# A change to a kernel

A Trainium2 kernel in Tile for eight cores. Each change is traced through the code before it is run; then its result is given, and at the end why.

## The inputs

From the reference program:

~~~python
kernel_name = 'mk_macaron_d1_jaxref_r4_0318c1'
_drawn_inputs = setup_float32
def setup_float32(seed: int=0):
    np.random.seed(seed)
    _w = jnp.asarray
    def _L0_attn_setup():
        import jax, jax.numpy as jnp
        import numpy as np
        NUM_HEADS = 16
        ROPE_BASE = 10000.0
        QK_GAIN_INIT = 12.0
        EPS = 1e-06
        ROPE_MASK = jnp.asarray(np.tile([1.0, 0.0], NUM_HEADS // 2), dtype=jnp.float32)
        def _rope_cos_sin(seqlen, head_dim, dtype):
            half = head_dim // 2
            inv_freq = ROPE_BASE ** (-jnp.arange(0, half, dtype=jnp.float32) / half)
            theta = jnp.arange(seqlen, dtype=jnp.float32)[:, None] * inv_freq[None, :]
            return (jnp.cos(theta).astype(dtype), jnp.sin(theta).astype(dtype))
        def _apply_rope(t, cos, sin):
            d2 = t.shape[-1] // 2
            t1, t2 = (t[..., :d2], t[..., d2:])
            c = cos[None, :, None, :]
            s = sin[None, :, None, :]
            return jnp.concatenate([t1 * c - t2 * s, t1 * s + t2 * c], axis=-1)
        def _unit_norm(t):
            return t * jax.lax.rsqrt(jnp.sum(t * t, axis=-1, keepdims=True) + EPS)
        key = jax.random.key(0)
        k0, k1, k2 = jax.random.split(key, 3)
        B, S, Dm = (2, 512, 512)
        x = jax.random.normal(k0, (B, S, Dm), dtype=jnp.float32)
        w_qkv = jax.random.normal(k1, (Dm, 3 * Dm), dtype=jnp.float32) * Dm ** (-0.5)
        w_out = jax.random.normal(k2, (Dm, Dm), dtype=jnp.float32) * Dm ** (-0.5)
        q_gain = jnp.full((NUM_HEADS,), QK_GAIN_INIT, dtype=jnp.float32)
        return {'x': x, 'w_qkv': w_qkv, 'w_out': w_out, 'q_gain': q_gain}
    _L0_attn_in = _L0_attn_setup()
    def _L0_ffn_setup():
        import jax, jax.numpy as jnp
        import numpy as np
        DIM_IN = 512
        DIM_HIDDEN = 2048
        key = jax.random.key(0)
        k_x, k_g, k_u, k_d = jax.random.split(key, 4)
        s_in = 1.0 / np.sqrt(DIM_IN)
        s_hid = 1.0 / np.sqrt(DIM_HIDDEN)
        x = jax.random.normal(k_x, (4, 512, DIM_IN), dtype=jnp.float32)
        w_gate = jax.random.uniform(k_g, (DIM_HIDDEN, DIM_IN), jnp.float32, -s_in, s_in)
        w_up = jax.random.uniform(k_u, (DIM_HIDDEN, DIM_IN), jnp.float32, -s_in, s_in)
        w_down = jax.random.uniform(k_d, (DIM_IN, DIM_HIDDEN), jnp.float32, -s_hid, s_hid)
        return {'x': x, 'w_gate': w_gate, 'w_up': w_up, 'w_down': w_down}
    _L0_ffn_in = _L0_ffn_setup()
    _d = {'L0_attn_x': _L0_attn_in['x'], 'L0_attn_w_qkv': _L0_attn_in['w_qkv'], 'L0_attn_w_out': _L0_attn_in['w_out'], 'L0_attn_q_gain': _L0_attn_in['q_gain'], 'L0_ffn_w_gate': _L0_ffn_in['w_gate'], 'L0_ffn_w_up': _L0_ffn_in['w_up'], 'L0_ffn_w_down': _L0_ffn_in['w_down']}
    _x0 = _d['L0_attn_x']
    _d['L0_attn_x'] = jax.random.normal(jax.random.fold_in(jax.random.key(0), 1), (8, 512, 512), dtype=_x0.dtype)
    del _x0
    return _d
def setup_float32(seed=0):
    import zlib
    import numpy as np
    out = dict(_drawn_inputs(seed))
    spreads = {'L0_attn_q_gain': (12.0, 0.2)}
    factors = {}
    for name, (base, spread) in spreads.items():
        noise = np.random.default_rng([zlib.crc32(name.encode()), seed]).standard_normal(out[name].shape)
        drawn = base * np.exp(spread * noise) if base else spread * noise
        out[name] = jnp.asarray(drawn.astype(out[name].dtype))
    for name, factor in factors.items():
        out[name] = (out[name] * factor).astype(out[name].dtype)
    return out
def setup_inputs():
    return {k: jnp.asarray(v).astype(jnp.bfloat16) for k, v in setup_float32(0).items()}
~~~

## The kernel

This version passes the check below.

~~~python
import numpy as np
import ml_dtypes
import concourse.bass as bass
from concourse import mybir
BF = mybir.dt.bfloat16
F32 = mybir.dt.float32
I32 = mybir.dt.int32
ACT = mybir.ActivationFunctionType
ALU = mybir.AluOpType
AX = mybir.AxisListType
NH, D, S, DM, DH = 16, 32, 512, 512, 2048
def input_shard_spec():
    return {"L0_attn_x": (("core_a", "core_b", "hbm"), None, None)}
def _tables():
    half = D // 2
    inv = (10000.0 ** (-np.arange(half, dtype=np.float32) / np.float32(half))).astype(np.float32)
    th = np.arange(S, dtype=np.float32)[:, None] * inv[None, :]
    c, s = np.cos(th), np.sin(th)
    tab = np.concatenate([c, c, -s, s], axis=1).astype(np.float32)
    tab = tab.reshape(4, 128, 64).transpose(1, 0, 2)
    return np.ascontiguousarray(tab.astype(ml_dtypes.bfloat16))
def kernel(tc, ins, outs):
    nc = tc.nc
    out = outs[0]
    x = ins["L0_attn_x"]
    v, act, pe, gp = nc.vector, nc.scalar, nc.tensor, nc.gpsimd
    ident_d = nc.inline_tensor(np.eye(128, dtype=np.float32).astype(ml_dtypes.bfloat16))
    rope_d = nc.inline_tensor(_tables())
    with tc.sbuf_pool(name="const", bufs=1) as cp, tc.sbuf_pool(name="work", bufs=2) as wp, \
         tc.psum_pool(name="pffn", bufs=3) as pffn, tc.psum_pool(name="pst", bufs=1) as pst, \
         tc.psum_pool(name="pmm", bufs=2) as pmm, tc.psum_pool(name="pat", bufs=1) as pat:
        xs = cp.tile([128, 4, DM], BF, name="xs")
        for hf in range(2):
            nc.sync.dma_start(out=xs[:, 2 * hf:2 * hf + 2, :],
                              in_=x[0, 256 * hf:256 * hf + 256, :].rearrange("(t p) d -> p t d", p=128))
        ident = cp.tile([128, 128], BF, name="ident")
        nc.scalar.dma_start(out=ident[:], in_=ident_d[:, :])
        rope = cp.tile([128, 4, 64], BF, name="rope")
        nc.scalar.dma_start(out=rope[:], in_=rope_d[:, :, :])
        gain = cp.tile([128, NH], BF, name="gain")
        nc.scalar.dma_start(out=gain[:], in_=ins["L0_attn_q_gain"][None, :].to_broadcast([128, NH]))
        wg = [cp.tile([128, 4, 512], BF, name=f"wg{c}") for c in range(4)]
        wu = [cp.tile([128, 4, 512], BF, name=f"wu{c}") for c in range(4)]
        for c in range(4):
            for w, src in ((wg, "L0_ffn_w_gate"), (wu, "L0_ffn_w_up")):
                nc.sync.dma_start_transpose(out=w[c][:], in_=ins[src][512 * c:512 * c + 512, :])
        wd = [cp.tile([128, 4, 512], BF, name=f"wd{c}") for c in range(4)]
        for c in range(4):
            nc.sync.dma_start_transpose(out=wd[c][:], in_=ins["L0_ffn_w_down"][:, 512 * c:512 * c + 512])
        wqkv = cp.tile([128, 4, 3 * DM], BF, name="wqkv")
        nc.sync.dma_start(out=wqkv[:], in_=ins["L0_attn_w_qkv"].rearrange("(k p) n -> p k n", p=128))
        wo = cp.tile([128, 4, DM], BF, name="wo")
        nc.sync.dma_start(out=wo[:], in_=ins["L0_attn_w_out"].rearrange("(k p) n -> p k n", p=128))
        vaug = cp.tile([128, 4, NH, 33], BF, name="vaug")
        gp.memset(vaug[:], 1.0)
        qT = cp.tile([128, 4, S], BF, name="qT")
        kT = cp.tile([128, 4, S], BF, name="kT")
        x1 = cp.tile([128, 4, DM], F32, name="x1")
        x2 = cp.tile([128, 4, DM], F32, name="x2")
        mine = [cp.tile([128, DM], BF, name=f"mine{b}") for b in range(4)]
        every = [cp.tile([128, 8, DM], BF, name=f"every{b}") for b in range(4)]
        nhalf = cp.tile([128, 1], F32, name="nhalf")
        gp.memset(nhalf[:], -0.5)
        def ln(src, b, nm, pool=None):
            st = wp.tile([128, 6], F32, name="st")
            mv = wp.tile([128, 2], F32, name="mv")
            rs = wp.tile([128, 1], F32, name="rs")
            v.bn_stats(st[:], src[:, b, :])
            v.bn_aggr(mv[:], st[:])
            gp.tensor_scalar(rs[:], mv[:, 1:2], 1e-5, 1.0, op0=ALU.add, op1=ALU.mult)
            gp.tensor_tensor(rs[:], rs[:], nhalf[:], ALU.pow)
            xn = wp.tile([128, DM], BF, name="xn")
            v.tensor_scalar(xn[:], src[:, b, :], mv[:, 0:1], rs[:], op0=ALU.subtract, op1=ALU.mult)
            yield
            ps = (pool or pmm).tile([128, 4, 128], BF, name="tp", tag="mm")
            for k in range(4):
                pe.transpose(ps[:, k, :], xn[:, 128 * k:128 * k + 128], ident[:])
            act.copy(nm, ps[:])
            yield
        def ffn(xnT, blocks, silu, store):
            n = 128 * len(blocks)
            m = 512 // n
            gT = wp.tile([128, 16, n], BF, name=f"gT{n}")
            for j in range(16 // m):
                pg = pffn.tile([128, m, n], F32, name="pg", tag="f")
                pu = pffn.tile([128, m, n], F32, name="pu", tag="f")
                for w, p in ((wg, pg), (wu, pu)):
                    for i in range(m):
                        hb = m * j + i
                        for k in range(4):
                            pe.matmul(p[:, i, :], w[hb // 4][:, k, 128 * (hb % 4):128 * (hb % 4) + 128], xnT[:, k, :],
                                      start=k == 0, stop=k == 3)
                    if w is wg:
                        yield
                sg = wp.tile([128, m, n], BF, name="sg")
                if silu:
                    act.activation(sg[:], pg[:], ACT.Silu)
                    v.tensor_tensor(gT[:, m * j:m * j + m, :], sg[:], pu[:], ALU.mult)
                else:
                    act.activation(sg[:], pg[:], ACT.Tanh, scale=0.5)
                    sh = wp.tile([128, m, n], BF, name="sh")
                    v.scalar_tensor_tensor(sh[:], sg[:], 1.0, pg[:], op0=ALU.add, op1=ALU.mult)
                    v.tensor_tensor(gT[:, m * j:m * j + m, :], sh[:], pu[:], ALU.mult)
                yield
            for i, b in enumerate(blocks):
                pd = pffn.tile([128, DM], F32, name="pd", tag="f")
                for hb in range(16):
                    pe.matmul(pd[:], gT[:, hb, 128 * i:128 * i + 128], wd[hb // 4][:, hb % 4, :],
                              start=hb == 0, stop=hb == 15)
                    if hb % 4 == 3 and hb != 15:
                        yield
                store(b, pd, 0.5 if silu else 0.25)
                yield
        def store1(b, pd, sc):
            v.scalar_tensor_tensor(x1[:, b, :], pd[:], sc, xs[:, b, :], op0=ALU.mult, op1=ALU.add)
        def store2(b, pd, sc):
            v.scalar_tensor_tensor(mine[b][:], pd[:], sc, x2[:, b, :], op0=ALU.mult, op1=ALU.add)
        def qkv(b):
            xnT = wp.tile([128, 4, 128], BF, name="xnTa")
            yield from ln(x1, b, xnT[:])
            pqk = []
            for c in (2, 0, 1):
                p = pmm.tile([128, DM], F32, name="pq", tag="mm")
                for k in range(4):
                    pe.matmul(p[:], xnT[:, k, :], wqkv[:, k, 512 * c:512 * c + 512], start=k == 0, stop=k == 3)
                pqk.append(p)
                if c == 2:
                    act.copy(vaug[:, b, :, 0:32], p[:].rearrange("p (h d) -> p h d", h=NH))
            pqk = pqk[1:]
            sq = wp.tile([128, 2, DM], F32, name="sq")
            for c in range(2):
                act.activation(sq[:, c, :], pqk[c][:], ACT.Square)
            ss = wp.tile([128, 32], F32, name="ss")
            v.tensor_reduce(ss[:], sq[:].rearrange("p c (h d) -> p (c h) d", d=D), axis=AX.X, op=ALU.add)
            yield
            xe = wp.tile([128, 32], F32, name="xe")
            y = wp.tile([128, 32], F32, name="y")
            w = wp.tile([128, 32], F32, name="w")
            v.tensor_scalar(xe[:], ss[:], 1e-6, None, op0=ALU.add)
            v.tensor_scalar(y[:].bitcast(I32), xe[:].bitcast(I32), -0.5, 1597463007.0, op0=ALU.mult, op1=ALU.add)
            for _ in range(2):
                gp.tensor_tensor(w[:], y[:], y[:], ALU.mult)
                gp.tensor_tensor(w[:], w[:], xe[:], ALU.mult)
                gp.tensor_scalar(w[:], w[:], -0.5, 1.5, op0=ALU.mult, op1=ALU.add)
                gp.tensor_tensor(y[:], y[:], w[:], ALU.mult)
            gp.tensor_tensor(y[:, 0:16], y[:, 0:16], gain[:], ALU.mult)
            qk = wp.tile([128, 32, D], BF, name="qk")
            for c in range(2):
                v.tensor_tensor(qk[:, 16 * c:16 * c + 16, :], pqk[c][:].rearrange("p (h d) -> p h d", h=NH),
                                y[:, 16 * c:16 * c + 16].unsqueeze(2).to_broadcast([128, 16, D]), ALU.mult)
            yield
            ev = qk[:].rearrange("p (e o) d -> p e o d", o=2)[:, :, 0, :]
            ra = wp.tile([128, 16, D], BF, name="ra")
            rb = wp.tile([128, 16, D], BF, name="rb")
            cc = rope[:, b, 0:32].unsqueeze(1).to_broadcast([128, 16, 32])
            s1 = rope[:, b, 32:48].unsqueeze(1).to_broadcast([128, 16, 16])
            s2 = rope[:, b, 48:64].unsqueeze(1).to_broadcast([128, 16, 16])
            gp.tensor_tensor(rb[:, :, 0:16], ev[:, :, 16:32], s1, ALU.mult)
            v.tensor_tensor(rb[:, :, 16:32], ev[:, :, 0:16], s2, ALU.mult)
            v.tensor_tensor(ra[:], ev, cc, ALU.mult)
            v.tensor_tensor(ev, ra[:], rb[:], ALU.add)
            yield
            pt = pmm.tile([128, 8, 128], BF, name="pt", tag="mm")
            for g in range(8):
                pe.transpose(pt[:, g, :], qk[:, 4 * g:4 * g + 4, :].rearrange("p h d -> p (h d)"), ident[:])
            yield
            v.tensor_copy(qT[:, :, 128 * b:128 * b + 128], pt[:, 0:4, :])
            act.copy(kT[:, :, 128 * b:128 * b + 128], pt[:, 4:8, :])
            yield
        def attn(b):
            ng = 4 // (b + 1)
            w = 128 * (b + 1)
            yn = wp.tile([128, DM], BF, name="yn")
            py, last = [None, None], [None, None]
            def pv(gs, rp, pT):
                for gi, g in enumerate(gs):
                    for hh in range(2):
                        h = 4 * g + 2 * rp + hh
                        hg = h // 8
                        if py[hg] is None:
                            py[hg] = pat.tile([128, 8, 33], F32, name="py", tag="mm")
                        for t in range(b + 1):
                            c0 = gi * w + 128 * t
                            m = pe.matmul(py[hg][:, h - 8 * hg, :], pT[:, hh, c0:c0 + 128], vaug[:, t, h, :],
                                          start=t == 0, stop=t == b)
                            if last[hg] is not None:
                                tc.add_manual_dep(m.ins, last[hg].ins.name, mybir.DependencyInfo(
                                    mybir.DependencyClass.NoSync, mybir.DependencyReason.DATA), reason="bank order")
                            last[hg] = m
                            done[hg] += 1
                for hg in range(2):
                    if done[hg] == 8 * (b + 1):
                        done[hg] = 0
                        rc = wp.tile([128, 8], F32, name="rc")
                        v.reciprocal(rc[:], py[hg][:, :, 32])
                        v.tensor_tensor(yn[:, 256 * hg:256 * hg + 256].rearrange("p (h d) -> p h d", d=D),
                                        py[hg][:, :, 0:32], rc[:].unsqueeze(2).to_broadcast([128, 8, D]), ALU.mult)
            done = [0, 0]
            gsets = [list(range(g0, min(g0 + ng, 4))) for g0 in range(0, 4, ng)]
            prev = None
            for gs in gsets:
                for rp in range(2):
                    st = pst.tile([128, 2, 512], F32, name="st")
                    pT = wp.tile([128, 2, 512], BF, name="pT", bufs=4)
                    for gi, g in enumerate(gs):
                        for t in range(b + 1):
                            for hh in range(2):
                                r = 64 * rp + 32 * hh
                                c0 = gi * w + 128 * t
                                pe.matmul(st[:, hh, c0:c0 + 128], kT[r:r + 32, g, 128 * t:128 * t + 128],
                                          qT[r:r + 32, g, 128 * b:128 * b + 128], start=True, stop=True)
                    nn = len(gs) * w
                    act.activation(pT[:, :, 0:nn], st[:, :, 0:nn], ACT.Exp)
                    dg = pT[:, :, 0:nn].rearrange("p h (g c) -> p h g c", c=w)[:, :, :, 128 * b:128 * b + 128]
                    gp.affine_select(out=dg, in_=dg, pattern=[[0, 2], [0, len(gs)], [1, 128]],
                                     compare_op=ALU.is_ge, fill=0.0, base=0, channel_multiplier=-1)
                    yield
                    if prev is not None:
                        pv(*prev)
                        yield
                    prev = (gs, rp, pT)
            pv(*prev)
            yield
            pt = pat.tile([128, 4, 128], BF, name="pty", tag="mm")
            for g in range(4):
                pe.transpose(pt[:, g, :], yn[:, 128 * g:128 * g + 128], ident[:])
            yT = wp.tile([128, 4, 128], BF, name="yT")
            act.copy(yT[:], pt[:])
            yield
            po = pat.tile([128, DM], F32, name="po", tag="mm")
            for k in range(4):
                pe.matmul(po[:], yT[:, k, :], wo[:, k, :], start=k == 0, stop=k == 3)
            v.tensor_tensor(x2[:, b, :], po[:], x1[:, b, :], ALU.add)
            yield
        def run(g):
            for _ in g:
                pass
        xf = [cp.tile([128, 4, 128], BF, name=f"xf{b}") for b in range(4)]
        def tail(b):
            yield from attn(b)
            yield from ln(x2, b, xf[b][:], pat)
        def both(*gs):
            gs = list(gs)
            while gs:
                for g in list(gs):
                    if next(g, "end") == "end":
                        gs.remove(g)
                    else:
                        yield
        def weave(m, nm, f, nf):
            fi = 0
            for mi in range(1000):
                with tc.high_priority(4000):
                    if next(m, "end") == "end":
                        break
                while fi < (mi + 1) * nf // nm:
                    if next(f, "end") == "end":
                        break
                    fi += 1
            run(f)
        xA = cp.tile([128, 4, 256], BF, name="xA")
        xB = [cp.tile([128, 4, 128], BF, name=f"xB{i}") for i in range(2)]
        for b in range(2):
            run(ln(xs, b, xA[:, :, 128 * b:128 * b + 128]))
        run(ffn(xA, [0, 1], True, store1))
        for b in range(2):
            run(ln(xs, 2 + b, xB[b][:]))
        def first():
            yield from qkv(0)
            yield from both(tail(0), qkv(1))
        weave(first(), 24, ffn(xB[0], [2], False, store1), 12)
        weave(both(tail(1), qkv(2)), 21, ffn(xB[1], [3], False, store1), 12)
        with tc.collective(replica_groups=[list(range(8))], shared_outs=[e[:] for e in every], sems=4) as cc:
            def store2g(b, pd, sc):
                store2(b, pd, sc)
                cc.remote_dma_broadcast_einops(every[b][:], mine[b][:], remote_sem=cc.sems[b], repeat="R p f -> S p R f")
            weave(both(tail(2), qkv(3)), 28, ffn(xf[0], [0], False, store2g), 12)
            weave(tail(3), 21, ffn(xf[1], [1], False, store2g), 12)
            run(ffn(xf[2], [2], False, store2g))
            run(ffn(xf[3], [3], True, store2g))
            for b in range(4):
                cc.wait_inc(cc.sems[b], 16, acquire=[every[b][:]])
                nc.sync.dma_start(out=out[:, 128 * b:128 * b + 128, :].rearrange("r p f -> p r f"), in_=every[b][:])
~~~

## The check

Each version is built for the chip and then run in the instruction-level simulator with its race detector on. The run must end, and the outputs must be finite and agree with the reference within bounds. A version can fail by a data race, a semaphore race, a deadlock, NaN or inf, wrong values, a read of memory that it has not written, or a refusal by the build. The simulator fills memory that was never written with NaN and refuses most reads of bytes that still belong to an earlier tile. Tile gives a tile its slot at its first write; tiles of one tag take their slots in the order in which the code first writes them, while other ready work may be reordered; a deadlock over slots is found when the kernel is built.

## Change 1, to the kernel above

~~~diff
--- before.py
+++ after.py
@@ -27,7 +27,7 @@
     ident_d = nc.inline_tensor(np.eye(128, dtype=np.float32).astype(ml_dtypes.bfloat16))
     rope_d = nc.inline_tensor(_tables())
     with tc.sbuf_pool(name="const", bufs=1) as cp, tc.sbuf_pool(name="work", bufs=2) as wp, \
-         tc.psum_pool(name="pffn", bufs=3) as pffn, tc.psum_pool(name="pst", bufs=1) as pst, \
+         tc.psum_pool(name="pffn", bufs=3) as pffn, tc.psum_pool(name="pst", bufs=2) as pst, \
          tc.psum_pool(name="pmm", bufs=2) as pmm, tc.psum_pool(name="pat", bufs=1) as pat:
         xs = cp.tile([128, 4, DM], BF, name="xs")
         for hf in range(2):
@@ -53,7 +53,9 @@
         nc.sync.dma_start(out=wo[:], in_=ins["L0_attn_w_out"].rearrange("(k p) n -> p k n", p=128))
         vaug = cp.tile([128, 4, NH, 33], BF, name="vaug")
         gp.memset(vaug[:], 1.0)
-        qT = cp.tile([128, 4, S], BF, name="qT")
+        qz = [cp.tile([128, 4, 4, 128], BF, name=f"qz{i}") for i in range(2)]
+        for i in range(2):
+            gp.memset(qz[i][:], 0.0)
         kT = cp.tile([128, 4, S], BF, name="kT")
         x1 = cp.tile([128, 4, DM], F32, name="x1")
         x2 = cp.tile([128, 4, DM], F32, name="x2")
@@ -80,7 +82,7 @@
         def ffn(xnT, blocks, silu, store):
             n = 128 * len(blocks)
             m = 512 // n
-            gT = wp.tile([128, 16, n], BF, name=f"gT{n}")
+            gT = wp.tile([128, 16, n], BF, name=f"gT{n}", bufs=1 if n == 256 else 2)
             for j in range(16 // m):
                 pg = pffn.tile([128, m, n], F32, name="pg", tag="f")
                 pu = pffn.tile([128, m, n], F32, name="pu", tag="f")
@@ -127,99 +129,93 @@
                 if c == 2:
                     act.copy(vaug[:, b, :, 0:32], p[:].rearrange("p (h d) -> p h d", h=NH))
             pqk = pqk[1:]
-            sq = wp.tile([128, 2, DM], F32, name="sq")
-            for c in range(2):
-                act.activation(sq[:, c, :], pqk[c][:], ACT.Square)
+            raw = wp.tile([128, 32, D], BF, name="raw")
+            sq = wp.tile([128, 32, D], F32, name="sq", bufs=1)
             ss = wp.tile([128, 32], F32, name="ss")
-            v.tensor_reduce(ss[:], sq[:].rearrange("p c (h d) -> p (c h) d", d=D), axis=AX.X, op=ALU.add)
-            yield
-            xe = wp.tile([128, 32], F32, name="xe")
-            y = wp.tile([128, 32], F32, name="y")
-            w = wp.tile([128, 32], F32, name="w")
-            v.tensor_scalar(xe[:], ss[:], 1e-6, None, op0=ALU.add)
-            v.tensor_scalar(y[:].bitcast(I32), xe[:].bitcast(I32), -0.5, 1597463007.0, op0=ALU.mult, op1=ALU.add)
-            for _ in range(2):
-                gp.tensor_tensor(w[:], y[:], y[:], ALU.mult)
-                gp.tensor_tensor(w[:], w[:], xe[:], ALU.mult)
-                gp.tensor_scalar(w[:], w[:], -0.5, 1.5, op0=ALU.mult, op1=ALU.add)
-                gp.tensor_tensor(y[:], y[:], w[:], ALU.mult)
-            gp.tensor_tensor(y[:, 0:16], y[:, 0:16], gain[:], ALU.mult)
-            qk = wp.tile([128, 32, D], BF, name="qk")
-            for c in range(2):
-                v.tensor_tensor(qk[:, 16 * c:16 * c + 16, :], pqk[c][:].rearrange("p (h d) -> p h d", h=NH),
-                                y[:, 16 * c:16 * c + 16].unsqueeze(2).to_broadcast([128, 16, D]), ALU.mult)
-            yield
-            ev = qk[:].rearrange("p (e o) d -> p e o d", o=2)[:, :, 0, :]
+            ev = raw[:].rearrange("p (e o) d -> p e o d", o=2)[:, :, 0, :]
             ra = wp.tile([128, 16, D], BF, name="ra")
             rb = wp.tile([128, 16, D], BF, name="rb")
             cc = rope[:, b, 0:32].unsqueeze(1).to_broadcast([128, 16, 32])
             s1 = rope[:, b, 32:48].unsqueeze(1).to_broadcast([128, 16, 16])
             s2 = rope[:, b, 48:64].unsqueeze(1).to_broadcast([128, 16, 16])
+            for c in range(2):
+                src = pqk[c][:].rearrange("p (h d) -> p h d", h=NH)
+                hs = slice(16 * c, 16 * c + 16)
+                act.activation(sq[:, hs, :], src, ACT.Square)
+                act.copy(raw[:, hs, :], src)
+                v.tensor_reduce(ss[:, hs], sq[:, hs, :], axis=AX.X, op=ALU.add)
+            yield
+            xe = wp.tile([128, 32], F32, name="xe")
+            y = wp.tile([128, 32], F32, name="y")
+            w = wp.tile([128, 32], F32, name="w")
+            u = wp.tile([128, 32], F32, name="u")
+            v.tensor_scalar(xe[:], ss[:], 1e-6, None, op0=ALU.add)
+            v.tensor_scalar(y[:].bitcast(I32), xe[:].bitcast(I32), -0.5, 1597463007.0, op0=ALU.mult, op1=ALU.add)
+            for _ in range(2):
+                v.scalar_tensor_tensor(u[:], xe[:], -0.5, y[:], op0=ALU.mult, op1=ALU.mult)
+                v.tensor_tensor(w[:], u[:], y[:], ALU.mult)
+                v.scalar_tensor_tensor(y[:], w[:], 1.5, y[:], op0=ALU.add, op1=ALU.mult)
+            v.tensor_tensor(y[:, 0:16], y[:, 0:16], gain[:], ALU.mult)
             gp.tensor_tensor(rb[:, :, 0:16], ev[:, :, 16:32], s1, ALU.mult)
-            v.tensor_tensor(rb[:, :, 16:32], ev[:, :, 0:16], s2, ALU.mult)
-            v.tensor_tensor(ra[:], ev, cc, ALU.mult)
-            v.tensor_tensor(ev, ra[:], rb[:], ALU.add)
+            gp.tensor_tensor(rb[:, :, 16:32], ev[:, :, 0:16], s2, ALU.mult)
+            gp.tensor_tensor(ra[:], ev, cc, ALU.mult)
+            gp.tensor_tensor(ev, ra[:], rb[:], ALU.add)
+            yield
+            qk = wp.tile([128, 32, D], BF, name="qk")
+            for c in (1, 0):
+                hs = slice(16 * c, 16 * c + 16)
+                v.tensor_tensor(qk[:, hs, :], raw[:, hs, :], y[:, hs].unsqueeze(2).to_broadcast([128, 16, D]), ALU.mult)
             yield
             pt = pmm.tile([128, 8, 128], BF, name="pt", tag="mm")
-            for g in range(8):
+            for g in (4, 5, 6, 7, 0, 1, 2, 3):
                 pe.transpose(pt[:, g, :], qk[:, 4 * g:4 * g + 4, :].rearrange("p h d -> p (h d)"), ident[:])
             yield
-            v.tensor_copy(qT[:, :, 128 * b:128 * b + 128], pt[:, 0:4, :])
             act.copy(kT[:, :, 128 * b:128 * b + 128], pt[:, 4:8, :])
+            for hh in range(4):
+                r = slice(32 * hh, 32 * hh + 32)
+                (v.tensor_copy if hh < 3 else act.copy)(qz[b % 2][r, :, hh, :], pt[r, 0:4, :])
             yield
         def attn(b):
-            ng = 4 // (b + 1)
-            w = 128 * (b + 1)
             yn = wp.tile([128, DM], BF, name="yn")
-            py, last = [None, None], [None, None]
-            def pv(gs, rp, pT):
-                for gi, g in enumerate(gs):
-                    for hh in range(2):
-                        h = 4 * g + 2 * rp + hh
-                        hg = h // 8
-                        if py[hg] is None:
-                            py[hg] = pat.tile([128, 8, 33], F32, name="py", tag="mm")
-                        for t in range(b + 1):
-                            c0 = gi * w + 128 * t
-                            m = pe.matmul(py[hg][:, h - 8 * hg, :], pT[:, hh, c0:c0 + 128], vaug[:, t, h, :],
-                                          start=t == 0, stop=t == b)
-                            if last[hg] is not None:
-                                tc.add_manual_dep(m.ins, last[hg].ins.name, mybir.DependencyInfo(
-                                    mybir.DependencyClass.NoSync, mybir.DependencyReason.DATA), reason="bank order")
-                            last[hg] = m
-                            done[hg] += 1
-                for hg in range(2):
-                    if done[hg] == 8 * (b + 1):
-                        done[hg] = 0
-                        rc = wp.tile([128, 8], F32, name="rc")
-                        v.reciprocal(rc[:], py[hg][:, :, 32])
-                        v.tensor_tensor(yn[:, 256 * hg:256 * hg + 256].rearrange("p (h d) -> p h d", d=D),
-                                        py[hg][:, :, 0:32], rc[:].unsqueeze(2).to_broadcast([128, 8, D]), ALU.mult)
-            done = [0, 0]
-            gsets = [list(range(g0, min(g0 + ng, 4))) for g0 in range(0, 4, ng)]
-            prev = None
-            for gs in gsets:
-                for rp in range(2):
-                    st = pst.tile([128, 2, 512], F32, name="st")
-                    pT = wp.tile([128, 2, 512], BF, name="pT", bufs=4)
-                    for gi, g in enumerate(gs):
-                        for t in range(b + 1):
-                            for hh in range(2):
-                                r = 64 * rp + 32 * hh
-                                c0 = gi * w + 128 * t
-                                pe.matmul(st[:, hh, c0:c0 + 128], kT[r:r + 32, g, 128 * t:128 * t + 128],
-                                          qT[r:r + 32, g, 128 * b:128 * b + 128], start=True, stop=True)
-                    nn = len(gs) * w
-                    act.activation(pT[:, :, 0:nn], st[:, :, 0:nn], ACT.Exp)
-                    dg = pT[:, :, 0:nn].rearrange("p h (g c) -> p h g c", c=w)[:, :, :, 128 * b:128 * b + 128]
-                    gp.affine_select(out=dg, in_=dg, pattern=[[0, 2], [0, len(gs)], [1, 128]],
-                                     compare_op=ALU.is_ge, fill=0.0, base=0, channel_multiplier=-1)
+            ts = [b] + list(range(b))
+            py = None
+            last = None
+            pend = []
+            def pv(g, pTs):
+                nonlocal py, last
+                if g % 2 == 0:
+                    py, last = pat.tile([128, 8, 33], F32, name="py", tag="mm"), None
+                for hh in range(4):
+                    h = 4 * g + hh
+                    for t in ts:
+                        m = pe.matmul(py[:, h % 8, :], pTs[t][:, hh, :], vaug[:, t, h, :], start=t == ts[0], stop=t == ts[-1])
+                        if last is not None:
+                            tc.add_manual_dep(m.ins, last.ins.name, mybir.DependencyInfo(
+                                mybir.DependencyClass.NoSync, mybir.DependencyReason.DATA), reason="bank order")
+                        last = m
+                if g % 2 == 1:
+                    hg = g // 2
+                    rc = wp.tile([128, 8], F32, name="rc")
+                    v.reciprocal(rc[:], py[:, :, 32])
+                    v.tensor_tensor(yn[:, 256 * hg:256 * hg + 256].rearrange("p (h d) -> p h d", d=D),
+                                    py[:, :, 0:32], rc[:].unsqueeze(2).to_broadcast([128, 8, D]), ALU.mult)
+            for g in range(4):
+                pTs = {}
+                for t in ts:
+                    st = pst.tile([128, 4, 128], F32, name="st")
+                    pT = wp.tile([128, 4, 128], BF, name="pT", bufs=10)
+                    pe.matmul(st[:], kT[:, g, 128 * t:128 * t + 128], qz[b % 2][:, g, :, :], start=True, stop=True)
+                    act.activation(pT[:], st[:], ACT.Exp)
+                    if t == b:
+                        gp.affine_select(out=pT[:], in_=pT[:], pattern=[[0, 4], [1, 128]],
+                                         compare_op=ALU.is_ge, fill=0.0, base=0, channel_multiplier=-1)
+                    pTs[t] = pT
                     yield
-                    if prev is not None:
-                        pv(*prev)
-                        yield
-                    prev = (gs, rp, pT)
-            pv(*prev)
+                if pend:
+                    pv(*pend.pop())
+                    yield
+                pend.append((g, pTs))
+            pv(*pend.pop())
             yield
             pt = pat.tile([128, 4, 128], BF, name="pty", tag="mm")
             for g in range(4):
~~~

### Trace

1. The hunks, in the diff's order.
   - `pst` goes from 1 to 2 bufs.
   - `qT` becomes two zeroed tiles `qz`, each [128, 4, 4, 128] BF.
   - `gT256` gets 1 buf.
   - `qkv`: `raw` is new and `sq` has 1 buf. Rope runs on un-normalised `raw`, the Newton steps move from `gp` to `v` with a new `u`, and `qk` is a new product. Transposes run k first. `kT` is filled by one copy and `qz` by four partition-sliced copies.
   - `attn`: scores are one [128, 4, 128] matmul per (g, t), `pT` is [128, 4, 128] with 10 bufs, `ts` puts the diagonal first, and `pv` handles one g per call.

2. PSUM. The old `st` was 2·512·4 = 4 KiB, two banks, one buf. The new `st` is 4·128·4 = 2 KiB, one bank, two bufs. The total is 3 + 2 + 2 + 1 = 8 banks, as many as exist. Each score matmul writes 512 fp32 columns, exactly one bank, which is the limit the Trainium skill gives for one matmul.

3. SBUF, change per partition. `qz` replaces `qT`: +4096. `gT256`: −8192. `raw`: +4096. `sq`: −4096. `pT`: 8192 to 10240, +2048. `u`: +256. The sum is −1792 bytes, so the layout shrinks.

4. Single-buffer tags. Is `gT256` ever needed twice? Only `ffn(xA, [0, 1], ...)` has n = 256, so no. `sq` with one buf is written by `act` and reduced by `v` in the same `qkv`. The next `qkv`'s Square waits on that reduce, which depends on nothing later.

5. `qz` contents. `gp.memset(qz[i][:], 0.0)` covers each tile. `pt[:, g, :]` holds heads 4g..4g+3 with partition 32·hh + d. The copy `qz[b % 2][r, :, hh, :]` takes `pt[r, 0:4, :]`, shape [32, 4, 128] on both sides, with start partitions 0, 32, 64, 96 equal for input and output. Slot hh is therefore nonzero only in its own 32 partitions. A later block rewrites exactly those bytes, so the zeros survive.

6. Score matmul. `kT[:, g, 128*t:128*t+128]` is [128, 128], and `qz[b % 2][:, g, :, :]` is [128, 4, 128]. Contracting over 128 partitions leaves, for column (hh, q), only head hh's 32 products, because the other rows meet zeros. All of `kT`'s block t was written by `act.copy(kT..., pt[:, 4:8, :])`, so no NaN multiplies a zero. Output is keys on partitions and queries on the free axis, as before.

7. Reuse of `qz`. Can `qkv(b+1)` overwrite what `attn(b)` reads? `both(tail(1), qkv(2))` reads `qz[1]` and writes `qz[0]`; `both(tail(2), qkv(3))` reads `qz[0]` and writes `qz[1]`. The older readers, `attn(0)` and `attn(1)`, are emitted in earlier weaves, so the write-after-read edges come from tile history. The parity closes it.

8. Mask. `pattern=[[0, 4], [1, 128]]` with `channel_multiplier=-1` gives query minus key, kept when ≥ 0. It runs only at `t == b`; earlier key blocks need no mask. The tile is entirely written by Exp first.

9. PV accumulation. For b = 0, `ts = [0]`, so start and stop fall on one matmul. For b = 2, `ts = [2, 0, 1]`: start at t = 2, stop at t = 1. For b = 3, `[3, 0, 1, 2]`. Eight heads share one bank, and a start clears that bank's written bits. Could a head's start land inside another head's open group? Loop t is inside hh, and `tc.add_manual_dep(m.ins, last.ins.name, ...)` chains each matmul to the one before, across hh and from even g into odd g. TensorE matmuls run in program order by the Trainium skill, so each group closes before the next start.

10. `py` lifetime. pv(0) makes `py`, pv(1) finishes heads 4–7, and `v.reciprocal` and the multiply follow. pv(2) makes the next tile and sets `last` to None; with one `pat` slot its first write waits for those reads. Nothing else in `pat` is written between pv(0) and pv(1): only one tail is live at a time, and `qkv` uses `pmm`. The `nonlocal` names are bound in `attn` before the calls.

11. `pT` slots at b = 3. g = 0 takes 4 and g = 1 takes 4, then pv(0) is emitted. g = 2 makes tiles 9–12; tile 11 waits for tile 1, released by pv(0), which needs only its `pT` tiles, `vaug` and the `pat` slot. That slot's earlier tiles all drain without waiting on later scores. No cycle arises. For `st`, the third tile waits for the first's Exp, whose `pT` slot is available likewise.

12. `pmm`, two slots: tp, pq(2), pq(0), pq(1), pt in that order. pq(1) waits for the `vaug` copy of pq(2). `pt` waits for Square and `act.copy(raw...)` of pq(0). All are ahead of it.

13. Rope before norm. Both q and k are scaled per head by `y`, and the rotation mixes only elements of one head, so the two commute. `ev` selects even heads of the 32, as before. `rb` low half is t2·(−s), high half t1·s, and `ra` takes `ev` before `gp.tensor_tensor(ev, ra[:], rb[:], ALU.add)` overwrites it. All GpSimd operands are in SBUF on matching partitions.

14. Newton. `u = -0.5·xe·y`, `w = u·y`, `y = (w + 1.5)·y` is the old formula. Two rounds remain, and the gain multiplies `y[:, 0:16]` afterwards. These reads after writes on `v` are ordered by the semaphores Tile generates. Both SBUF inputs of each instruction start at partition 0.

15. Precision. `raw` adds one bf16 rounding before the rotation; norms still use fp32 squares from PSUM. The logits have magnitude near the gain, about 12 to 18, and independent errors of about 2^-9 per element largely average over 32 products. Exp of 18 is finite. This is a small addition to existing rounding.

16. Bank sharing on `pt`: `act.copy` into `kT`, three `v.tensor_copy` and one `act.copy` read one bank. The Trainium skill makes two engines on one bank and quadrant an error, reads included. Tile's bank tracking serialises two engines within a tensor, which closes this. `pqk` is now read by `act` alone.

17. Weave counts change with the new yields, but `run(f)` drains the filler and the loop ends at "end". `x1` blocks 2 and 3 are still stored before `qkv(2)` and `qkv(3)` are emitted.

18. No fault stands. The riskiest new access is the full-height read of `qz`, closed by its memset and the four quadrant copies; the shared `py` bank is closed by the manual chain. The forecast is a pass, with the extra rounding the main remaining doubt.

Verdict before the run: it passes the check (chance of passing: 87 in 100).

### Result

The version passed the check.

## Why change 1 passed

A near version was refused by the build:

~~~text
ValueError: Not enough space for pool "work" with 67.5 kb per partition, max_allocated=0 in MemoryType.SB. There was 62.90625 kb per partition left
Pool allocated at kernel.py:38
~~~

From that version to this one:

~~~diff
--- before.py
+++ after.py
@@ -83,5 +83,5 @@
             n = 128 * len(blocks)
             m = 512 // n
-            gT = wp.tile([128, 16, n], BF, name=f"gT{n}")
+            gT = wp.tile([128, 16, n], BF, name=f"gT{n}", bufs=1 if n == 256 else 2)
             for j in range(16 // m):
                 pg = pffn.tile([128, m, n], F32, name="pg", tag="f")
@@ -131,5 +131,5 @@
             pqk = pqk[1:]
             raw = wp.tile([128, 32, D], BF, name="raw")
-            sq = wp.tile([128, 32, D], F32, name="sq")
+            sq = wp.tile([128, 32, D], F32, name="sq", bufs=1)
             ss = wp.tile([128, 32], F32, name="ss")
             ev = raw[:].rearrange("p (e o) d -> p e o d", o=2)[:, :, 0, :]
~~~

The place where the near version failed is the SBUF space of pool `work`. The change adds `raw` (2 × 2048 = 4096 bytes), `u` (256) and ten `pT` slots (10240 against 8192). In `const`, two `qz` tiles replace `qT`, 4096 bytes more.

The near version left both tags at the pool's two buffers, and the build refused it: "67.5 kb per partition", with "62.90625 kb per partition left", so 4.59375 short. The printed tiles, small ones rounded up to 32 bytes, add up to 69120 bytes, the same 67.5.

Two lines differ. `bufs=1 if n == 256 else 2` drops one slot of 16 × 256 × 2 = 8192 bytes. `sq` with `bufs=1` drops 32 × 32 × 4 = 4096. The pool becomes 55.5, which fits with 7.40625 to spare. By this count the `gT` line alone would give 59.5 and fit, and the `sq` line alone 63.5 and not; neither was run.

One slot is safe in both places. Only `ffn(xA, [0, 1], True, store1)` has n = 256, and a second `sq` merely waits for the `v.tensor_reduce` of the first. The deciding rule, bufs times tile size within the space left, comes from the message and the code. The simulator's pass settles nothing about the chip.

The trace in hindsight. The forecast was right. Steps 3 and 4 decided it: the recount confirms −1792 bytes against the passing kernel, made of +4096 in `const` and −5888 in `work`, and one slot is enough for `gT256` and `sq`. The trace formed no pool total; the message supplies the near version's, and 55.5 follows from it.

Step 15 is false in "The logits have magnitude near the gain": q and k are unit-normalised, so the gain is an upper bound on the magnitude. Its range "about 12 to 18" is a guess, since the drawn gains are not printed.

The pass settles, for this check's inputs, the doubt about the extra bf16 rounding in `raw`, and finds no deadlock over the `pT`, `pat` or `pmm` slots.

To carry over. When a rewrite adds work tiles or slots, total bufs times bytes for every tag in the pool against the space left. Where a tag is cut to one buffer, check that its next tile waits only on reads that can finish without it.
